# Rotary cross-attention followed by a routed, sign-weighted feed-forward layer

A Trainium2 kernel in raw Bass, and a series of changes to it. Each change is traced through the code, then its result is given.

The kernel walks numbered slots, one key/value head of one quarter of the tiles at a time. A slot may project the current head, run attention for the head of the slot before, pass a feed-forward tile and take in a tile for the next quarter. ScalarE and Pool split streamed weights into high and low parts, and TensorE forms six projections per slot in the three `chunk` PSUM banks. For rotary embedding ScalarE copies crossed halves of a bank into `swp`, and VectorE forms the cosine and sine products and their sum in `kT` or `qT`. Every engine runs its own instruction stream, ordered by semaphores, many of whose counts grow with `s.U`; with `KQ` = 5, `PROJ` = 6 and `CH` = 10, those factors turn a slot number into a count.

## The inputs

The reference program's inputs, by name, type and shape:

~~~text
x: float32 [32, 64, 512]
ctx_4096: float32 [32, 64, 512]
pos_BxS2: int32 [32, 64]
mask_BxSxS2_ik0: int32 [32, 64, 64]
L0_xattn_Wq: float32 [512, 4096]
L0_xattn_Wk: float32 [512, 1024]
L0_xattn_Wv: float32 [512, 1024]
L0_xattn_Wo: float32 [4096, 512]
L0_ffn_weight: float32 [512, 512]
L0_ffn_bias: float32 [512]
L0_ffn_gate_w: float32 [8, 512]
L0_ffn_in_channel_scale: float32 [8, 512]
L0_ffn_out_channel_scale: float32 [8, 512]
~~~

## The kernel

This version passes the check below. Parts that the changes do not touch are left out, as marked.

~~~python
import concourse.bass as bass
from concourse import mybir
from contextlib import ExitStack
F32 = mybir.dt.float32
F32R = mybir.dt.float32r
I32 = mybir.dt.int32
ALU = mybir.AluOpType
ACT = mybir.ActivationFunctionType
AX = mybir.AxisListType
def attention_ffn(nc, x, ctx_in, pos, mask, wq, wk, wv, wo, ffn_w, ffn_bias, gate_w, in_scale, out_scale,
                  rope, out):
    B, S, E = x.shape
    D = 128
    H, KVH = wq.shape[1] // D, wk.shape[1] // D
    HG = H // KVH
    NE = gate_w.shape[0]
    MAXPOS = rope.shape[0]
    P = 128
    EC = E // P
    QT = 4
    TILES = B * S // P
    PAIRS = TILES // QT
    BT = PAIRS * P
    SLOTS = QT * KVH
    KQ = 1 + HG
    PROJ = KQ + 1
    CH = PROJ + HG
    RING = 5
    WRING = 3
    TJ = 2
    DUOS = PAIRS // 2
    ROOT_SCALE = float(D) ** -0.25
    MASKED = -1.0e9
    EPS = 1e-5
    STREAM = [0, 1, 2, 3, 6, 4, 7, 5, 8, 9]
    PLACE = [STREAM.index(c) for c in range(CH)]
# ... lines 37 to 45 left out
    with stack:
        def sb(name, shape, dt=F32):
            return stack.enter_context(nc.sbuf_tensor(name, shape, dt))
        def sem(name):
            return stack.enter_context(nc.semaphore(name))
# ... lines 51 to 95 left out
        chunk = [stack.enter_context(nc.psum_tensor(f"chunk{i}", [P, 512], F32)) for i in range(3)]
        sc_ps, tr_ps, aux = (stack.enter_context(nc.psum_tensor(n, [P, 512], F32)) for n in ("sc_ps", "tr_ps", "aux"))
        o_both = stack.enter_context(nc.psum_tensor("o_ps", [P, 2, 512], F32))
        o_ps = [o_both[:, i, :] for i in range(2)]
        C_BANK, X_BANK = [aux, sc_ps, tr_ps, o_ps[0]], [chunk[0], chunk[2], o_ps[1], aux]
        ROWS_BANK, SGN_BANK, GATE_BANK = [sc_ps, tr_ps], [sc_ps, tr_ps, o_ps[0], aux], o_ps[1]
        x_first = [x_tile, f_tile, fT, y]
        class FfnBuffers:
            def __init__(self, stat, mv, var, rstd, bank, tile, tile_T, route, routeT, rexp, rmax, rsum, rrec, xs_hi, xs_lo, y):
                self.stat, self.mv, self.var, self.rstd = stat, mv, var, rstd
                self.bank, self.tile, self.tile_T = bank, tile, tile_T
                self.route, self.routeT, self.rexp = route, routeT, rexp
                self.rmax, self.rsum, self.rrec = rmax, rsum, rrec
                self.xs_hi, self.xs_lo, self.y = xs_hi, xs_lo, y
# ... lines 110 to 116 left out
                             xT_hi[:, p, 0:E], xT_lo[:, p, 0:E],
                             (cosT if p < 2 else sinT)[:, bass.ts(p % 2, E)]) for p in range(PAIRS)]
        OUT_BANK = [0, 1, 2, 0]
        PROJ_BANK = [1, 2, 0, 1, 2, 1]
        raw_in = [sem(f"raw_in{r}") for r in range(RING)]
        x_in, c_in, rows_in, mask_in, res_in = (sem(n) for n in ("x_in", "c_in", "rows_in", "mask_in", "res_in"))
        pos_in, gate_in, fw_in, sc_in, bias_in = (sem(n) for n in ("pos_in", "gate_in", "fw_in", "sc_in", "bias_in"))
        out_done = sem("out_done")
        c_first_in, x_first_in = ([sem(f"{n}{p}") for p in range(PAIRS)] for n in ("c_first_in", "x_first_in"))
        pos_first_ok, rows_first_in, route_ok = sem("pos_first_ok"), sem("rows_first_in"), sem("route_ok")
        waits_passed, ident_ok, zeros_ok, consts = (sem(n) for n in ("waits_passed", "ident_ok", "zeros_ok", "consts"))
        pos1, pos2, gate_tr, gate_ok = (sem(n) for n in ("pos1", "pos2", "gate_tr", "gate_ok"))
        fw_neg, fw_sgn, fw_tr, fw_ok, sc_hi, sc_lo = (sem(n) for n in ("fw_neg", "fw_sgn", "fw_tr", "fw_ok", "sc_hi", "sc_lo"))
        wsplit_hi, wsplit_lo = sem("wsplit_hi"), sem("wsplit_lo")
        proj_done, outproj_done = sem("proj_done"), sem("outproj_done")
        swapped, cos_done, sin_done, roped = sem("swapped"), sem("cos_done"), sem("sin_done"), sem("roped")
        vT_ok, v_tr, v_h, v_ok = sem("vT_ok"), sem("v_tr"), sem("v_h"), sem("v_ok")
        scores_done, masked, maxed = sem("scores_done"), sem("masked"), sem("maxed")
        exped, recd, probs_ok = sem("exped"), sem("recd"), sem("probs_ok")
        probs_tr, pT_h, pT_l = sem("probs_tr"), sem("pT_h"), sem("pT_l")
        pv_done, o_hi, o_lo, added, fill_ok = (sem(n) for n in ("pv_done", "o_hi", "o_lo", "added", "fill_ok"))
        pos_ok, rows_tr, rope_ok = sem("pos_ok"), sem("rows_tr"), sem("rope_ok")
        x_st1, x_st2, x_st3, x_st4, xn_ok = (sem(n) for n in ("x_st1", "x_st2", "x_st3", "x_st4", "xn_ok"))
        x_tr, x_hi, x_lo, c_tr, c_hi, c_lo = (sem(n) for n in ("x_tr", "x_hi", "x_lo", "c_tr", "c_hi", "c_lo"))
        f_st1, f_st2, f_st3, f_st4, fn_ok = (sem(n) for n in ("f_st1", "f_st2", "f_st3", "f_st4", "fn_ok"))
        fn_tr, fn_T, lg_done, rm_ok, re_ok, rr_ok = (sem(n) for n in ("fn_tr", "fn_T", "lg_done", "rm_ok", "re_ok", "rr_ok"))
        rt_ok, rt_tr, rt_hi, rt_lo = (sem(n) for n in ("rt_ok", "rt_tr", "rt_hi", "rt_lo"))
        isc_done, xs_ok, xs_h, xs_l, osc_done, osc_ok = (sem(n) for n in ("isc_done", "xs_ok", "xs_h", "xs_l", "osc_done", "osc_ok"))
        f_done, biased, y_mul, y_ok = (sem(n) for n in ("f_done", "biased", "y_mul", "y_ok"))
        LAST_STEPS = 8
        block = stack.enter_context(nc.Block())
# ... lines 148 to 164 left out
        def last_tile(p):
            return TILES - PAIRS + p, PAIRS + p, at_end[p]
# ... lines 167 to 177 left out
        def quarter(eng, slot, q, has_ffn, has_intake):
            first = isinstance(q, int) and q == 0
            slot(Slot(q, 0, False, has_intake and not first))
            slot(Slot(q, 1, False, has_intake and not first))
            with eng.Fori(TJ, TJ + PAIRS) as g:
                slot(Slot(q, g, has_ffn, first, has_intake))
            with eng.Fori(TJ + PAIRS, KVH) as g:
                slot(Slot(q, g, False, has_intake and not first))
        def tile_in(s, i):
            return (s.q + 1) * PAIRS + i, (1 - s.side) * PAIRS + i
        def jobs_of(s):
            i = s.g - TJ
            t = tile_in(s, i if s.residual else s.g if isinstance(s.g, int) else s.g - PAIRS) if s.intake else None
            f = ((s.q - 1) * PAIRS + i, (1 - s.side) * PAIRS + i) if s.ffn else None
            return t, f, tile_in(s, i) if s.residual else None
        def one(tile):
            return slice(tile, tile + 1) if isinstance(tile, int) else bass.ds(tile, 1)
        def span(start, n):
            return slice(start, start + n) if isinstance(start, int) else bass.ds(start, n)
        def row(buffer, tile):
            return buffer[:, one(tile), :].rearrange("p a n -> p (a n)")
        def row_of(dram, t):
            return dram[bass.ds(t, 1)].rearrange("a p n -> (a p) n")
        def by_chunk(bank):
            return bank[:, :].rearrange("p (c n) -> p c n", n=P)
        def flat(ap):
            return ap.rearrange("p c n -> p (c n)")
        def heads_of_o(p):
            return o_both[:, :, bass.ts(p % 2, HG * S)].rearrange("p b (h s) -> p b h s", h=HG)
        def rope_out(j):
            if j == 0:
                return kT[:, :], lambda ap: ap
            h = j - 1
            dst = qT[:, h // 2, :].rearrange("p (b a s) -> p b a s", a=2, s=S)[:, :, h % 2, :]
            return dst, lambda ap: ap.rearrange("p (b s) -> p b s", s=S)
        def flat2(buffer):
            return buffer[:, :, :].rearrange("p b n -> p (b n)")
        def wait_alone(eng, semaphore, count):
            eng.wait_ge(semaphore, count)
            eng.sem_inc(waits_passed, 1)
        @block.sync
        def _(sp):
            def load_tile(t):
                sp.wait_ge(c_tr, t)
                sp.dma_start(c_tile[:, :], row_of(ctx_t, t)).then_inc(c_in, 16)
                sp.wait_ge(x_tr, t)
                sp.dma_start(x_tile[:, :], row_of(x_t, t)).then_inc(x_in, 16)
            def load_weights(s):
                for n in range(CH):
# ... lines 227 to 240 left out
                    else:
                        sp.dma_start(raw[:, r, :], wo[bass.ts(grp * HG + (c - PROJ), D), :]).then_inc(raw_in[r], 16)
            def load_mask(q):
                for h in range(2):
                    sp.dma_start(msk[h * S:(h + 1) * S, :, :].rearrange("s n (b t) -> s n b t", b=2),
                                 mask_t[bass.ds(q * PAIRS, PAIRS)].rearrange("n s b t -> s n b t")).then_inc(mask_in, 16)
# ... lines 247 to 276 left out
        def _(pool):
            def gather_rows(dst, positions):
                return nc.gpsimd.indirect_dma_start(dst, None, rope, bass.IndirectOffsetOnAxis(ap=positions, axis=0))
            nc.gpsimd.memset(ident[:, :], 0.0).then_inc(ident_ok, 1)
            pool.wait_ge(ident_ok, 1)
            nc.gpsimd.affine_select(out=ident[:, :], in_=ident[:, :], compare_op=ALU.not_equal, fill=1.0,
                                    base=0, pattern=[[-1, P]], channel_multiplier=1).then_inc(ident_ok, 1)
            nc.gpsimd.memset(half[:, :], -0.5).then_inc(consts, 1)
            wait_alone(pool, pos_first_ok, 1)
            for p in range(PAIRS):
                gather_rows(rows_first[:, p, :], pos_first[:, p:p + 1]).then_inc(rows_first_in, 16)
            for zeros in (gate_raw[:, :], in_raw[:, :], out_raw, route[:, :]):
                nc.gpsimd.memset(zeros, 0.0).then_inc(zeros_ok, 1)
            pool.wait_ge(consts, 1)
            pool.wait_ge(x_st3, PAIRS)
            nc.gpsimd.tensor_tensor(s_rstd[:, :], s_var[:, :], half[:, :], ALU.pow).then_inc(x_st4, PAIRS)
            def split_lo(s, n):
                c = STREAM[n] if s.proj else PROJ + n
                pool.wait_ge(wsplit_hi, s.U * CH + n + 1)
                if c < PROJ:
                    hi, lo = flat(w_hi[:, c % WRING, :, :]), flat(w_lo[:, c % WRING, :, :])
                else:
                    hi, lo = wo_hi[:, c - PROJ, :], wo_lo[:, c - PROJ, :]
                nc.gpsimd.tensor_tensor(lo, raw[:, n % RING, :], hi.bitcast(F32), ALU.subtract).then_inc(wsplit_lo, 1)
            def gather(t):
                wait_alone(pool, pos_ok, t + 1)
                gather_rows(rows[:, :], pos_one[:, :]).then_inc(rows_in, 16)
            def x_root(t):
                pool.wait_ge(x_st3, t + 1)
                nc.gpsimd.tensor_tensor(x_rstd[:, :], x_var[:, :], half[:, 0:1], ALU.pow).then_inc(x_st4, 1)
            def f_root(f, b):
                pool.wait_ge(f_st3, f + 1)
                nc.gpsimd.tensor_tensor(b.rstd, b.var, half[:, 0:1], ALU.pow).then_inc(f_st4, 1)
            def add_bias(f, place):
                pool.wait_ge(fn_ok, f + 1)
                nc.gpsimd.tensor_tensor(row(acc, place), row(acc, place), bias_b[:, :], ALU.add).then_inc(biased, 1)
            def xs_lo_split(f, b):
                pool.wait_ge(xs_h, f + 1)
                nc.gpsimd.tensor_tensor(b.xs_lo, b.tile_T, b.xs_hi.bitcast(F32), ALU.subtract).then_inc(xs_l, 1)
            def add_residual(f, place, b):
                wait_alone(pool, y_mul, f + 1)
                nc.gpsimd.tensor_tensor(b.y, b.y, row(acc, place), ALU.add).then_inc(y_ok, 1)
            def slot(s):
                t, f, residual = jobs_of(s)
                if s.intake:
                    gather(t[0])
                    x_root(t[0])
                if s.ffn:
                    f_root(f[0], in_slot)
                if s.proj:
                    for n in range(3):
                        split_lo(s, n)
                if s.ffn:
                    add_bias(*f)
                if s.proj:
                    split_lo(s, 3)
                    split_lo(s, 4)
                if s.first_proj:
                    wait_alone(pool, rows_tr, PAIRS)
                    nc.gpsimd.memset(scores[:, :, :], MASKED).then_inc(fill_ok, 1)
                if s.proj:
                    split_lo(s, 5)
                    split_lo(s, 6)
                    split_lo(s, 7)
                if s.ffn:
                    xs_lo_split(f[0], in_slot)
                if s.proj:
                    split_lo(s, 8)
                    split_lo(s, 9)
                if s.ffn:
                    add_residual(*f, in_slot)
                if s.number == 1:
                    pool.wait_ge(bias_in, 16)
                if s.new_mask:
                    wait_alone(pool, exped, s.U * DUOS)
                    nc.gpsimd.memset(scores[:, :, :], MASKED).then_inc(fill_ok, 1)
                if s.number == SLOTS:
                    for n in range(HG):
                        split_lo(s, n)
            def last_step(s, step, p):
                f, place, b = last_tile(p)
                if step == 0 and p == 0:
                    wait_alone(pool, roped, SLOTS * KQ)
                    nc.gpsimd.memset(swp[:, 0, :], 0.0).then_inc(route_ok, 1)
                if step == 0:
                    f_root(f, b)
# ... lines 363 to 370 left out
        def _(act):
            def copy(dst, src):
                return nc.scalar.activation(dst, src, ACT.Copy)
            def scaled(dst, src):
                return nc.scalar.activation(dst, src, ACT.Copy, scale=ROOT_SCALE)
            def split_hi(s, n):
                c = STREAM[n] if s.proj else PROJ + n
                r = n % RING
                act.wait_ge(raw_in[r], 16 * ((CH // RING) * s.U + n // RING + 1))
                if c < PROJ:
                    if not (s.first_proj and c < WRING):
                        act.wait_ge(proj_done, s.U * PROJ + c - WRING + 1)
                    hi = flat(w_hi[:, c % WRING, :, :])
                else:
                    if s.wo:
                        act.wait_ge(outproj_done, (s.U - 1) * PAIRS)
                    hi = wo_hi[:, c - PROJ, :]
                copy(hi, raw[:, r, :]).then_inc(wsplit_hi, 1)
            def v_in_rows(s):
                act.wait_ge(v_tr, s.U)
                if not s.first_attn:
                    act.wait_ge(pv_done, (s.U - 1) * DUOS)
                copy(flat2(v_hi), tr_ps[:, :]).then_inc(v_h, 1)
            def exp_duo(s, d):
                n = (s.U - 1) * DUOS + d
                act.wait_ge(maxed, n + 1)
                if not s.first_attn:
                    act.wait_ge(probs_tr, n - 1)
                for k in range(8):
                    last = nc.scalar.activation(probs[:, d, bass.ts(k, S)], scores[:, 2 * d + k // 4, bass.ts(k % 4, S)], ACT.Exp,
                                                bias=neg_max[:, d, k:k + 1], accum_out=ssum[:, d, k:k + 1])
                last.then_inc(exped, 1)
            def pT_hi_split(s, d):
                n = (s.U - 1) * DUOS + d
                act.wait_ge(probs_tr, n + 1)
                if not (s.first_attn and d == 0):
                    act.wait_ge(pv_done, n)
                copy(flat2(pT_hi), tr_ps[:, :]).then_inc(pT_h, 1)
            def out_hi(s, p):
                act.wait_ge(pv_done, (s.U - 1) * DUOS + p // 2 + 1)
                if not s.first_attn:
                    act.wait_ge(outproj_done, (s.U - 2) * PAIRS + p + 1)
                copy(oT_hi[:, p, :, :].rearrange("p h (b s) -> p b h s", b=2), heads_of_o(p)).then_inc(o_hi, 1)
            def swap(s, j):
                bank = chunk[PROJ_BANK[j]]
                act.wait_ge(proj_done, s.U * PROJ + j + 1)
                if j >= 2:
                    act.wait_ge(roped, s.U * KQ + j - 1)
                elif not s.first_proj:
                    act.wait_ge(roped, s.U * KQ - j)
                b = swp[:, j % 2, :]
                copy(b[0:D // 2, :], bank[D // 2:D, :])
                copy(b[D // 2:D, :], bank[0:D // 2, :]).then_inc(swapped, 1)
            def v_out(s):
                act.wait_ge(proj_done, (s.U + 1) * PROJ)
                if s.first_proj:
                    act.wait_ge(sc_lo, 2)
                else:
                    act.wait_ge(v_tr, s.U)
                copy(vT[:, :], chunk[PROJ_BANK[PROJ - 1]][:, :]).then_inc(vT_ok, 1)
            def c_split(t, place):
                act.wait_ge(c_tr, t + 1)
                copy(cT_hi[:, :, span(place * P, P)], by_chunk(aux)).then_inc(c_hi, 1)
            def rope_tables(t, place):
                act.wait_ge(rows_tr, t + 1)
                scaled(cosT[:, span(place * P, P)], aux[:, 0:P])
                scaled(sinT[:, span(place * P, P)], aux[:, P:2 * P]).then_inc(rope_ok, 1)
            def x_split(t, place):
                act.wait_ge(x_tr, t + 1)
                copy(xT_hi[:, :, span(place * P, P)], by_chunk(aux)).then_inc(x_hi, 1)
            def f_transposed(f, b):
                act.wait_ge(fn_tr, f + 1)
                copy(b.tile_T, b.bank).then_inc(fn_T, 1)
            def router_exp(f, b):
                act.wait_ge(rm_ok, f + 1)
                nc.scalar.activation(b.rexp, b.bank[:, 0:NE], ACT.Exp, bias=b.rmax, accum_out=b.rsum).then_inc(re_ok, 1)
            def route_hi(f, b):
                act.wait_ge(rt_tr, f + 1)
                copy(b.routeT, b.bank[:, 0:P]).then_inc(rt_hi, 1)
            def xs_split(f, b):
                act.wait_ge(xs_ok, f + 1)
                copy(b.xs_hi, b.tile_T).then_inc(xs_h, 1)
            def out_scales(f, b):
                act.wait_ge(osc_done, f + 1)
                if b is in_slot:
                    act.wait_ge(out_done, 16 * (f + 1))
                copy(b.y, b.bank).then_inc(osc_ok, 1)
            def store(f, b):
                act.wait_ge(y_ok, f + 1)
                nc.scalar.dma_start(row_of(out_t, f), b.y).then_inc(out_done, 16)
            def load_residual(t, place):
                nc.scalar.dma_start(row(acc, place), row_of(x_t, t)).then_inc(res_in, 16)
            def slot(s):
# ... lines 464 to 472 left out
                    exp_duo(s, 0)
                if s.proj:
                    split_hi(s, 2)
                if s.intake:
                    rope_tables(*t)
                if s.ffn:
                    f_transposed(f[0], in_slot)
                if s.attn:
                    exp_duo(s, 1)
                if s.intake:
                    x_split(*t)
                if s.attn:
                    pT_hi_split(s, 0)
                if s.ffn:
                    router_exp(f[0], in_slot)
                if s.proj:
                    swap(s, 0)
                if s.attn:
                    pT_hi_split(s, 1)
                if s.number == SLOTS:
                    for n in range(HG):
                        split_hi(s, n)
                if s.proj:
                    split_hi(s, 3)
                    split_hi(s, 4)
                if s.attn:
                    out_hi(s, 0)
                    out_hi(s, 1)
                if s.proj:
                    swap(s, 1)
                if s.ffn:
                    route_hi(f[0], in_slot)
                if s.proj:
                    split_hi(s, 5)
                    split_hi(s, 6)
                if s.attn:
                    out_hi(s, 2)
                    out_hi(s, 3)
                if s.proj:
                    swap(s, 2)
                    split_hi(s, 7)
                if s.first_proj:
                    ffn_constants()
                if s.ffn:
                    xs_split(f[0], in_slot)
                    out_scales(f[0], in_slot)
                if s.proj:
                    swap(s, 3)
                    split_hi(s, 8)
                    split_hi(s, 9)
                if s.proj:
                    swap(s, 4)
                    v_out(s)
                if s.ffn:
                    store(f[0], in_slot)
                if s.residual:
                    load_residual(*residual)
            def last_step(s, step, p):
                f, _, b = last_tile(p)
                piece = [None, f_transposed, router_exp, route_hi, xs_split, out_scales, None, store][step]
                if piece:
                    piece(f, b)
            def ffn_constants():
                act.wait_ge(gate_tr, 1)
                copy(gateT[:, :, :], by_chunk(GATE_BANK)[:, :, 0:NE]).then_inc(gate_ok, 1)
                act.wait_ge(sc_in, 16 * 6)
                copy(in_sc[:, :], in_raw[:, :]).then_inc(sc_hi, 1)
                copy(out_sc[:, :], out_raw).then_inc(sc_hi, 1)
                for c in range(EC):
                    act.wait_ge(fw_tr, c + 1)
                    copy(sgnT[:, c, :], SGN_BANK[c][:, :]).then_inc(fw_ok, 1)
            def first_quarter():
                for p in range(PAIRS):
                    act.wait_ge(c_tr, p + 1)
                    copy(cT_hi[:, :, bass.ts(p, P)], by_chunk(C_BANK[p])).then_inc(c_hi, 1)
                split_hi(first_slot, 0)
                for p in range(PAIRS):
                    act.wait_ge(x_tr, p + 1)
                    copy(xT_hi[:, :, bass.ts(p, P)], by_chunk(X_BANK[p])).then_inc(x_hi, 1)
                split_hi(first_slot, 1)
                for i in range(PAIRS // 2):
                    act.wait_ge(rows_tr, 2 * i + 2)
                    scaled(cosT[:, bass.ts(i, 2 * P)], ROWS_BANK[i][:, 0:2 * P])
                    scaled(sinT[:, bass.ts(i, 2 * P)], ROWS_BANK[i][:, 2 * P:4 * P]).then_inc(rope_ok, 2)
            for p in range(PAIRS):
                nc.scalar.dma_start(acc[:, p, :], row_of(x_t, p)).then_inc(x_first_in[p], 16)
# ... lines 559 to 564 left out
        def _(dve):
            def lo_of(dst, src, hi):
                return nc.vector.tensor_tensor(dst, src, hi.bitcast(F32), ALU.subtract)
            def add_out(s, p):
                dve.wait_ge(outproj_done, (s.U - 2) * PAIRS + p + 1)
                a = row(acc, s.wo_side * PAIRS + p)
                nc.vector.tensor_tensor(a, chunk[OUT_BANK[p]][:, :], a, ALU.add).then_inc(added, 1)
            def soft_a(s, d):
                n = (s.U - 1) * DUOS + d
# ... lines 574 to 585 left out
            def soft_b(s, d):
                n = (s.U - 1) * DUOS + d
                e = probs[:, d, :].rearrange("p (k t) -> p k t", t=S)
                dve.wait_ge(exped, n + 1)
                nc.vector.reciprocal(srec[:, d, :], ssum[:, d, :]).then_inc(recd, 1)
                dve.wait_ge(recd, n + 1)
                nc.vector.tensor_tensor(e, e, srec[:, d, :].unsqueeze(2).to_broadcast([P, 8, S]),
                                        ALU.mult).then_inc(probs_ok, 1)
            def v_lo_split(s):
                dve.wait_ge(v_h, s.U)
                lo_of(flat2(v_lo), tr_ps[:, :],
                      flat2(v_hi)).then_inc(v_ok, 1)
            def pT_lo_split(s, d):
                dve.wait_ge(pT_h, (s.U - 1) * DUOS + d + 1)
                lo_of(flat2(pT_lo), tr_ps[:, :], flat2(pT_hi)).then_inc(pT_l, 1)
            def out_lo(s, p):
                dve.wait_ge(o_hi, (s.U - 1) * PAIRS + p // 2 * 2 + 2)
                lo_of(oT_lo[:, p, :, :].rearrange("p h (b s) -> p b h s", b=2), heads_of_o(p),
                      oT_hi[:, p, :, :].rearrange("p h (b s) -> p b h s", b=2)).then_inc(o_lo, 1)
            def rotate(s, j):
                k = j % 2
                here = span(s.side * BT, BT)
                dst, by_batch = rope_out(j)
                if s.attn and j == 0:
                    dve.wait_ge(scores_done, s.U * DUOS)
                dve.wait_ge(swapped, s.U * KQ + j + 1)
                nc.vector.tensor_tensor(dst, by_batch(chunk[PROJ_BANK[j]][:, :]), by_batch(cosT[:, here]), ALU.mult).then_inc(cos_done, 1)
                nc.vector.tensor_tensor(swp[:, k, :], swp[:, k, :], sinT[:, here], ALU.mult).then_inc(sin_done, 1)
                dve.wait_ge(cos_done, s.U * KQ + j + 1)
                dve.wait_ge(sin_done, s.U * KQ + j + 1)
                nc.vector.tensor_tensor(dst, dst, by_batch(swp[:, k, :]), ALU.add).then_inc(roped, 1)
            def pick_positions(t):
                dve.wait_ge(rows_tr, t)
                nc.vector.tensor_scalar(pos_one[:, :], pos_f[:, one(t)], 0.0, float(MAXPOS - 1), ALU.max, ALU.min).then_inc(pos_ok, 1)
            def tile_stats(src, stat, mv, var, st1, st2, st3, n):
                nc.vector.bn_stats(stat, src).then_inc(st1, 1)
                wait_alone(dve, st1, n + 1)
                nc.vector.bn_aggr(mv, stat).then_inc(st2, 1)
                dve.wait_ge(st2, n + 1)
                nc.vector.tensor_scalar(var, mv[:, 1:2], EPS, None, ALU.add).then_inc(st3, 1)
            def x_stats(t):
                dve.wait_ge(x_in, 16 * (t - PAIRS + 1))
                tile_stats(x_tile[:, :], x_stat[:, :], x_mv[:, :], x_var[:, :], x_st1, x_st2, x_st3, t)
            def x_norm(t):
                dve.wait_ge(x_st4, t + 1)
                nc.vector.tensor_scalar(x_tile[:, :], x_tile[:, :], x_mv[:, 0:1], x_rstd[:, :],
                                        ALU.subtract, ALU.mult).then_inc(xn_ok, 1)
            def c_lo_split(t, place):
                dve.wait_ge(c_hi, t + 1)
                lo_of(cT_lo[:, :, span(place * P, P)], by_chunk(aux), cT_hi[:, :, span(place * P, P)]).then_inc(c_lo, 1)
            def x_lo_split(t, place):
                dve.wait_ge(x_hi, t + 1)
                lo_of(xT_lo[:, :, span(place * P, P)], by_chunk(aux), xT_hi[:, :, span(place * P, P)]).then_inc(x_lo, 1)
            def f_stats(f, place, b):
                tile_stats(row(acc, place), b.stat, b.mv, b.var, f_st1, f_st2, f_st3, f)
            def f_norm(f, place, b):
                dve.wait_ge(f_st4, f + 1)
                nc.vector.tensor_scalar(b.tile, row(acc, place), b.mv[:, 0:1], b.rstd,
                                        ALU.subtract, ALU.mult).then_inc(fn_ok, 1)
            def router_max(f, b):
                dve.wait_ge(lg_done, f + 1)
                nc.vector.tensor_reduce(b.rmax, b.bank[:, 0:NE], AX.X, ALU.max, negate=True).then_inc(rm_ok, 1)
            def routing(f, b):
                dve.wait_ge(re_ok, f + 1)
                nc.vector.reciprocal(b.rrec, b.rsum).then_inc(rr_ok, 1)
                dve.wait_ge(rr_ok, f + 1)
                nc.vector.tensor_scalar(b.route[:, 0:96].rearrange("p (a n) -> p a n", n=32)[:, :, 0:NE],
                                        b.rexp.unsqueeze(1).to_broadcast([P, 3, NE]), b.rrec, None,
                                        ALU.mult).then_inc(rt_ok, 1)
            def route_lo(f, b):
                dve.wait_ge(rt_hi, f + 1)
                lo_of(b.routeT[64:96, :], b.bank[64:96, 0:P], b.routeT[64:96, :]).then_inc(rt_lo, 1)
            def scale_in(f, b):
                dve.wait_ge(isc_done, f + 1)
                nc.vector.tensor_tensor(b.tile_T, b.bank, b.tile_T, ALU.mult).then_inc(xs_ok, 1)
            def finish(f, b):
                dve.wait_ge(f_done, f + 1)
                dve.wait_ge(osc_ok, f + 1)
                nc.vector.tensor_tensor(b.y, b.bank, b.y, ALU.mult).then_inc(y_mul, 1)
            def slot(s):
                t, f, residual = jobs_of(s)
# ... lines 667 to 750 left out
            def first_positions():
                dve.wait_ge(pos_in, 16)
                nc.vector.tensor_copy(pos_f[:, :], pos_i[:, :]).then_inc(pos1, 1)
                dve.wait_ge(pos1, 1)
                nc.vector.tensor_scalar(pos_w[:, :], pos_f[:, :], 0.0, float(MAXPOS), ALU.is_lt, ALU.mult).then_inc(pos2, 1)
                dve.wait_ge(pos2, 1)
                nc.vector.tensor_tensor(pos_f[:, :], pos_f[:, :], pos_w[:, :], ALU.add).then_inc(pos1, 1)
                dve.wait_ge(pos1, 2)
                nc.vector.tensor_scalar(pos_first[:, :], pos_f[:, 0:PAIRS], 0.0, float(MAXPOS - 1),
                                        ALU.max, ALU.min).then_inc(pos_first_ok, 1)
                dve.sem_inc(pos_ok, PAIRS)
            def first_quarter():
                for p in range(PAIRS):
# ... lines 764 to 766 left out
                    here = bass.ts(p, P)
                    lo_of(cT_lo[:, :, here], by_chunk(C_BANK[p]), cT_hi[:, :, here]).then_inc(c_lo, 1)
                for p in range(PAIRS):
                    dve.wait_ge(x_st1, p + 1)
                    nc.vector.bn_aggr(s_mv[:, p, :], s_stat[:, p, :]).then_inc(x_st2, 1)
                dve.wait_ge(x_st2, PAIRS)
                nc.vector.tensor_scalar(s_var[:, :].unsqueeze(2), s_mv[:, :, 1:2], EPS, None, ALU.add).then_inc(x_st3, PAIRS)
                dve.wait_ge(x_st4, PAIRS)
                for p in range(PAIRS):
                    nc.vector.tensor_scalar(x_first[p][:, :], acc[:, p, :], s_mv[:, p, 0:1], s_rstd[:, p:p + 1],
                                            ALU.subtract, ALU.mult).then_inc(xn_ok, 1)
                for p in range(PAIRS):
                    dve.wait_ge(x_hi, p + 1)
                    here = bass.ts(p, P)
                    lo_of(xT_lo[:, :, here], by_chunk(X_BANK[p]), xT_hi[:, :, here]).then_inc(x_lo, 1)
            def ffn_constants():
                dve.wait_ge(fw_in, 16)
                for c in range(EC):
                    if c > 0:
                        dve.wait_ge(fw_sgn, c)
                    nc.vector.tensor_scalar(sign_scratch, fw[:, c, :], 0.0, None, ALU.is_lt).then_inc(fw_neg, 1)
                    dve.wait_ge(fw_neg, c + 1)
                    nc.vector.scalar_tensor_tensor(fw[:, c, :], fw[:, c, :], 0.0, sign_scratch,
                                                   ALU.is_gt, ALU.subtract).then_inc(fw_sgn, 1)
            def scales_lo():
                dve.wait_ge(sc_hi, 2)
                lo_of(in_sc[32:64, :], in_raw[32:64, :], in_sc[32:64, :]).then_inc(sc_lo, 1)
                lo_of(out_sc[32:64, :], out_raw[32:64, :], out_sc[32:64, :]).then_inc(sc_lo, 1)
# ... lines 795 to 798 left out
        def _(pe):
            def transpose(dst, src):
                return nc.tensor.transpose(dst, src, ident[:, :])
            def transpose_tile(bank, src):
                for c in range(EC):
                    last = transpose(bank[:, bass.ts(c, P)], src[:, bass.ts(c, P)])
                return last
            def split_products(bank, operands):
                last, n = None, len(operands)
                for i, (a_hi, a_lo, b_hi, b_lo) in enumerate(operands):
                    nc.tensor.matmul(bank, a_hi, b_hi, start=i == 0, stop=False)
                    nc.tensor.matmul(bank, a_hi, b_lo, start=False, stop=False)
                    last = nc.tensor.matmul(bank, a_lo, b_hi, start=False, stop=i == n - 1)
                return last
            def out_proj(s, p):
# ... lines 814 to 818 left out
                elif p == 0:
                    pe.wait_ge(cos_done, (s.U - 1) * KQ + 3)
                elif p == 1:
                    pe.wait_ge(vT_ok, s.U)
                else:
                    pe.wait_ge(cos_done, (s.U - 1) * KQ + 5)
                if p == 0:
                    pe.wait_ge(wsplit_lo, SLOTS * CH + HG if s.after_last else s.U * CH)
# ... lines 827 to 830 left out
            def v_rows(s):
                pe.wait_ge(vT_ok, s.U)
                if not s.first_attn:
                    pe.wait_ge(pT_l, (s.U - 1) * DUOS)
                for p in range(PAIRS):
                    last = transpose(tr_ps[:, bass.ts(p, D)], vT[:, bass.ts(p, P)])
                last.then_inc(v_tr, 1)
            def scores_of(s, d):
                n = (s.U - 1) * DUOS + d
                pe.wait_ge(roped, s.U * KQ)
                if not (s.first_attn and d == 0):
                    pe.wait_ge(masked, n)
                for p in (2 * d, 2 * d + 1):
                    for hp in range(HG // 2):
                        for b in range(2):
                            at, place = 2 * p + b, 4 * (p % 2) + 2 * hp + b
                            for a in range(2):
                                queries = slice(at * P + a * S, at * P + (a + 1) * S)
                                last = nc.tensor.matmul(sc_ps[a * S:(a + 1) * S, bass.ts(place, S)],
                                                        qT[:, hp, queries], kT[:, bass.ts(at, S)], start=True, stop=True)
                last.then_inc(scores_done, 1)
            def probs_T(s, d):
                n = (s.U - 1) * DUOS + d
                pe.wait_ge(probs_ok, n + 1)
                if d == 0:
                    pe.wait_ge(v_ok, s.U)
                else:
                    pe.wait_ge(pT_l, n)
                for k in range(4):
                    last = transpose(tr_ps[:, bass.ts(k, P)], probs[:, d, bass.ts(k, P)])
                last.then_inc(probs_tr, 1)
            def values(s, d):
                n = (s.U - 1) * DUOS + d
# ... lines 864 to 866 left out
                for i in range(2):
                    for k, (v, probs_of) in enumerate(((v_hi, pT_hi), (v_hi, pT_lo), (v_lo, pT_hi))):
                        for b in range(2):
                            keys = slice(b * S, (b + 1) * S)
                            last = nc.tensor.matmul(o_both[:, b, bass.ts(i, HG * S)], v[keys, 2 * d + i, :], probs_of[keys, i, :],
                                                    start=k == 0, stop=k == 2)
                last.then_inc(pv_done, 1)
            def project(s, j):
                if s.first_proj and j < 2:
# ... lines 876 to 880 left out
                elif j == 1 and not s.first_proj:
                    pe.wait_ge(cos_done, s.U * KQ)
                elif j == 2 and not s.first_proj:
                    pe.wait_ge(cos_done, (s.U - 1) * KQ + 3)
                elif j >= 3:
                    pe.wait_ge(cos_done, s.U * KQ + [1, 2, 4][j - 3])
                pe.wait_ge(wsplit_lo, s.U * CH + PLACE[j] + 1)
                src_hi, src_lo = (xT_hi, xT_lo) if 0 < j < PROJ - 1 else (cT_hi, cT_lo)
                here = span(s.side * BT, BT)
                split_products(chunk[PROJ_BANK[j]][:, :],
                               [(w_hi[:, j % WRING, c, :], w_lo[:, j % WRING, c, :], src_hi[:, c, here], src_lo[:, c, here])
                                for c in range(EC)]).then_inc(proj_done, 1)
            def t_context(t):
                pe.wait_ge(c_in, 16 * (t - PAIRS + 1))
                transpose_tile(aux, c_tile).then_inc(c_tr, 1)
            def t_rows(t):
                pe.wait_ge(c_lo, t + 1)
                pe.wait_ge(rows_in, 16 * (t - PAIRS + 1))
                transpose(aux[:, 0:P], rows[:, 0:P])
                transpose(aux[:, P:2 * P], rows[:, P:2 * P]).then_inc(rows_tr, 1)
            def t_x(t):
                pe.wait_ge(rope_ok, t + 1)
                pe.wait_ge(xn_ok, t + 1)
                transpose_tile(aux, x_tile).then_inc(x_tr, 1)
            def t_f(f, b):
                pe.wait_ge(fn_ok, f + 1)
                transpose_tile(b.bank, b.tile).then_inc(fn_tr, 1)
            def t_logits(f, b):
                pe.wait_ge(fn_T, f + 1)
                for c in range(EC):
                    last = nc.tensor.matmul(b.bank[:, 0:NE], b.tile_T[:, bass.ts(c, P)], gateT[:, c, :],
                                            start=c == 0, stop=c == EC - 1)
                last.then_inc(lg_done, 1)
            def t_route(f, b):
                pe.wait_ge(rt_ok, f + 1)
                transpose(b.bank[:, 0:P], b.route).then_inc(rt_tr, 1)
            def t_in_scales(f, b):
                pe.wait_ge(rt_lo, f + 1)
                for c in range(EC):
                    last = nc.tensor.matmul(b.bank[:, bass.ts(c, P)], in_sc[:, bass.ts(c, P)], b.routeT,
                                            start=True, stop=True)
                last.then_inc(isc_done, 1)
            def t_out_scales(f, b):
                pe.wait_ge(xs_ok, f + 1)
                nc.tensor.matmul(b.bank, b.routeT, out_sc[:, :], start=True, stop=True).then_inc(osc_done, 1)
            def t_product(f, b):
                pe.wait_ge(osc_ok, f + 1)
                pe.wait_ge(xs_l, f + 1)
                for c in range(EC):
                    nc.tensor.matmul(b.bank, b.xs_hi[:, bass.ts(c, P)], sgnT[:, c, :], start=c == 0, stop=False)
                    last = nc.tensor.matmul(b.bank, b.xs_lo[:, bass.ts(c, P)], sgnT[:, c, :],
                                            start=False, stop=c == EC - 1)
                last.then_inc(f_done, 1)
# ... lines 934 to 991 left out
            def last_step(s, step, p):
                f, _, b = last_tile(p)
                if step == 0:
                    out_proj(s, p)
                elif step < 7:
                    [t_f, t_logits, t_route, t_in_scales, t_out_scales, t_product][step - 1](f, b)
# ... lines 998 to 1014 left out
            def ffn_constants():
                pe.wait_ge(x_lo, PAIRS)
                pe.wait_ge(rope_ok, PAIRS)
                pe.wait_ge(gate_in, 16)
                transpose_tile(GATE_BANK, gate_raw).then_inc(gate_tr, 1)
                pe.wait_ge(fw_sgn, EC)
                for c in range(EC):
                    for o in range(EC):
                        last = transpose(SGN_BANK[c][:, bass.ts(o, P)], fw[:, o, bass.ts(c, P)])
                    last.then_inc(fw_tr, 1)
            first_quarter()
            run_slots(pe, slot, last_step)
_INS = ["x", "ctx_4096", "pos_BxS2", "mask_BxSxS2_ik0", "L0_xattn_Wq", "L0_xattn_Wk", "L0_xattn_Wv", "L0_xattn_Wo",
        "L0_ffn_weight", "L0_ffn_bias", "L0_ffn_gate_w", "L0_ffn_in_channel_scale", "L0_ffn_out_channel_scale"]
def rope_table(positions=512, dim=128, theta=10000.0):
    import numpy as np
    inv = (1.0 / np.float32(theta) ** (np.arange(0, dim, 2, dtype=np.float32) / np.float32(dim))).astype(np.float32)
    angle = np.arange(positions, dtype=np.float32)[:, None] * inv[None, :]
    c, s = np.cos(angle), np.sin(angle)
    return np.concatenate([c, c, -s, s], axis=1).astype(np.float32)
def kernel(**inputs):
# ... lines 1036 to 1041 left out
    args = [nc.dram_tensor(n, a.shape, mybir.dt.from_np(a.dtype), kind="ExternalInput").ap() for n, a in arrays.items()]
    shape = arrays["in_x"].shape
    args.append(nc.dram_tensor("result", shape, F32, kind="ExternalOutput").ap())
# ... lines 1045 to 1048 left out
~~~

## The check

Each version is built for the chip and then run in the instruction-level simulator with its race detector on. The run must end, and the outputs must be finite and agree with the reference within bounds. A version can fail by a data race (a PSUM bank conflict among them), a semaphore race, a deadlock, NaN or inf, wrong values, a read of memory that it has not written, or a refusal by the build. The simulator fills memory that was never written with NaN and refuses most reads of bytes that still belong to an earlier tile.

## Change 1, to the kernel above

This one passes the check and is taken as given; some later changes start from it.

~~~diff
--- before.py
+++ after.py
@@ -298,6 +298,11 @@
                 else:
                     hi, lo = wo_hi[:, c - PROJ, :], wo_lo[:, c - PROJ, :]
                 nc.gpsimd.tensor_tensor(lo, raw[:, n % RING, :], hi.bitcast(F32), ALU.subtract).then_inc(wsplit_lo, 1)
+            def rope_sum(s, j):
+                pool.wait_ge(sin_done, s.U * KQ + j + 1)
+                pool.wait_ge(cos_done, s.U * KQ + j + 1)
+                dst, by_batch = rope_out(j)
+                nc.gpsimd.tensor_tensor(dst, dst, by_batch(swp[:, j % 2, :]), ALU.add).then_inc(roped, 1)
             def gather(t):
                 wait_alone(pool, pos_ok, t + 1)
                 gather_rows(rows[:, :], pos_one[:, :]).then_inc(rows_in, 16)
~~~

## Change 2, on top of change 1

~~~diff
--- before.py
+++ after.py
@@ -129,7 +129,7 @@
         fw_neg, fw_sgn, fw_tr, fw_ok, sc_hi, sc_lo = (sem(n) for n in ("fw_neg", "fw_sgn", "fw_tr", "fw_ok", "sc_hi", "sc_lo"))
         wsplit_hi, wsplit_lo = sem("wsplit_hi"), sem("wsplit_lo")
         proj_done, outproj_done = sem("proj_done"), sem("outproj_done")
-        swapped, cos_done, sin_done, roped = sem("swapped"), sem("cos_done"), sem("sin_done"), sem("roped")
+        cos_done, sin_done, roped = sem("cos_done"), sem("sin_done"), sem("roped")
         vT_ok, v_tr, v_h, v_ok = sem("vT_ok"), sem("v_tr"), sem("v_h"), sem("v_ok")
         scores_done, masked, maxed = sem("scores_done"), sem("masked"), sem("maxed")
         exped, recd, probs_ok = sem("exped"), sem("recd"), sem("probs_ok")
@@ -340,14 +340,19 @@
                     wait_alone(pool, rows_tr, PAIRS)
                     nc.gpsimd.memset(scores[:, :, :], MASKED).then_inc(fill_ok, 1)
                 if s.proj:
+                    rope_sum(s, 0)
                     split_lo(s, 5)
                     split_lo(s, 6)
+                    rope_sum(s, 1)
                     split_lo(s, 7)
+                    rope_sum(s, 2)
                 if s.ffn:
                     xs_lo_split(f[0], in_slot)
                 if s.proj:
                     split_lo(s, 8)
+                    rope_sum(s, 3)
                     split_lo(s, 9)
+                    rope_sum(s, 4)
                 if s.ffn:
                     add_residual(*f, in_slot)
                 if s.number == 1:
@@ -416,16 +421,6 @@
                 if not s.first_attn:
                     act.wait_ge(outproj_done, (s.U - 2) * PAIRS + p + 1)
                 copy(oT_hi[:, p, :, :].rearrange("p h (b s) -> p b h s", b=2), heads_of_o(p)).then_inc(o_hi, 1)
-            def swap(s, j):
-                bank = chunk[PROJ_BANK[j]]
-                act.wait_ge(proj_done, s.U * PROJ + j + 1)
-                if j >= 2:
-                    act.wait_ge(roped, s.U * KQ + j - 1)
-                elif not s.first_proj:
-                    act.wait_ge(roped, s.U * KQ - j)
-                b = swp[:, j % 2, :]
-                copy(b[0:D // 2, :], bank[D // 2:D, :])
-                copy(b[D // 2:D, :], bank[0:D // 2, :]).then_inc(swapped, 1)
             def v_out(s):
                 act.wait_ge(proj_done, (s.U + 1) * PROJ)
                 if s.first_proj:
@@ -490,8 +485,6 @@
                     pT_hi_split(s, 0)
                 if s.ffn:
                     router_exp(f[0], in_slot)
-                if s.proj:
-                    swap(s, 0)
                 if s.attn:
                     pT_hi_split(s, 1)
                 if s.number == SLOTS:
@@ -503,8 +496,6 @@
                 if s.attn:
                     out_hi(s, 0)
                     out_hi(s, 1)
-                if s.proj:
-                    swap(s, 1)
                 if s.ffn:
                     route_hi(f[0], in_slot)
                 if s.proj:
@@ -514,7 +505,6 @@
                     out_hi(s, 2)
                     out_hi(s, 3)
                 if s.proj:
-                    swap(s, 2)
                     split_hi(s, 7)
                 if s.first_proj:
                     ffn_constants()
@@ -522,11 +512,8 @@
                     xs_split(f[0], in_slot)
                     out_scales(f[0], in_slot)
                 if s.proj:
-                    swap(s, 3)
                     split_hi(s, 8)
                     split_hi(s, 9)
-                if s.proj:
-                    swap(s, 4)
                     v_out(s)
                 if s.ffn:
                     store(f[0], in_slot)
@@ -613,12 +600,16 @@
                 dst, by_batch = rope_out(j)
                 if s.attn and j == 0:
                     dve.wait_ge(scores_done, s.U * DUOS)
-                dve.wait_ge(swapped, s.U * KQ + j + 1)
-                nc.vector.tensor_tensor(dst, by_batch(chunk[PROJ_BANK[j]][:, :]), by_batch(cosT[:, here]), ALU.mult).then_inc(cos_done, 1)
-                nc.vector.tensor_tensor(swp[:, k, :], swp[:, k, :], sinT[:, here], ALU.mult).then_inc(sin_done, 1)
-                dve.wait_ge(cos_done, s.U * KQ + j + 1)
-                dve.wait_ge(sin_done, s.U * KQ + j + 1)
-                nc.vector.tensor_tensor(dst, dst, by_batch(swp[:, k, :]), ALU.add).then_inc(roped, 1)
+                bank = chunk[PROJ_BANK[j]]
+                dve.wait_ge(proj_done, s.U * PROJ + j + 1)
+                if j >= 2:
+                    dve.wait_ge(roped, s.U * KQ + j - 1)
+                elif not s.first_proj:
+                    dve.wait_ge(roped, s.U * KQ - j)
+                for to, of in ((slice(0, D // 2), slice(D // 2, D)), (slice(D // 2, D), slice(0, D // 2))):
+                    last = nc.vector.tensor_tensor(swp[to, k, :], bank[of, :], sinT[to, here], ALU.mult)
+                last.then_inc(sin_done, 1)
+                nc.vector.tensor_tensor(dst, by_batch(bank[:, :]), by_batch(cosT[:, here]), ALU.mult).then_inc(cos_done, 1)
             def pick_positions(t):
                 dve.wait_ge(rows_tr, t)
                 nc.vector.tensor_scalar(pos_one[:, :], pos_f[:, one(t)], 0.0, float(MAXPOS - 1), ALU.max, ALU.min).then_inc(pos_ok, 1)
~~~

The change removes `swap` and `swapped`, has `rotate` multiply crossed halves of the bank by `sinT` into `swp`, and calls `rope_sum` on Pool. Two things are to be checked: whether each read of `sinT` and `cosT` in `rotate` is ordered after the ScalarE copies that fill them, and whether Pool's order of `rope_sum` and `split_lo` lets every wait be met.

In the first slot `rotate(s, 0)` reads `sinT[to, here]` over columns 0 to 511. ACT fills them in `first_quarter` with two copies of 256 columns that raise `rope_ok` to 4; they stand after the four `x_hi` copies and `split_hi(first_slot, 1)`. In the version it starts from, the `swapped` wait put DVE behind `swap`, which follows those copies on ACT's FIFO queue. The diff deletes that wait. In front of the read now stands `proj_done` >= 1. `project(s, 0)` takes `cT_hi` and `cT_lo`, and its `wsplit_lo` >= 1 reaches back to `split_hi(first_slot, 0)`; DVE's own `x_hi` >= 4 reaches the last x copy. Both precede the `sinT` copies on ACT, and the `roped` branches are skipped here.

On Pool, `rope_sum(s, 0)` to `rope_sum(s, 3)` need `wsplit_lo` 1 to 4 and `rope_sum(s, 4)` needs 6, all given by earlier `split_lo` calls. That order can be met. The first sine product, however, can read `sinT` while ACT is still filling it.

Verdict: it fails with a data race.

Result: the version failed with a data race.

~~~text
RaceCondition: Single-core race (core 0)
READ(sinT) without proper synchronization with prior op WRITE(sinT) which is Activation instruction #16, but this READ is only synchronized with Activation instructions through #13.
Prior Instruction I-1931 : ACT Activation out=[dt.float32@sinT_set:[[1024, 128], [1, 256]]] in=[dt.float32@sc_ps_set+256:[[512, 128], [1, 256]], 0, 0.29730177875068026, 0] func=ActivationFunctionType.Copy  update:S[rope_ok]+=2
Current Instruction I-3571 : DVE TensorTensor wait:S[proj_done]>=1 out=[dt.float32@swp_set:[[1024, 64], [1, 512]]] in=[dt.float32@chunk1_set+32768:[[512, 64], [1, 512]], dt.float32@sinT_set:[[1024, 64], [1, 512]]] op=AluOpType.mult 
~~~

## Change 3, to the kernel above

~~~diff
--- before.py
+++ after.py
@@ -517,11 +517,8 @@
                     xs_split(f[0], in_slot)
                     out_scales(f[0], in_slot)
                 if s.proj:
-                    swap(s, 3)
                     split_hi(s, 8)
                     split_hi(s, 9)
-                if s.proj:
-                    swap(s, 4)
                     v_out(s)
                 if s.ffn:
                     store(f[0], in_slot)
@@ -608,12 +605,18 @@
                 dst, by_batch = rope_out(j)
                 if s.attn and j == 0:
                     dve.wait_ge(scores_done, s.U * DUOS)
-                dve.wait_ge(swapped, s.U * KQ + j + 1)
-                nc.vector.tensor_tensor(dst, by_batch(chunk[PROJ_BANK[j]][:, :]), by_batch(cosT[:, here]), ALU.mult).then_inc(cos_done, 1)
-                nc.vector.tensor_tensor(swp[:, k, :], swp[:, k, :], sinT[:, here], ALU.mult).then_inc(sin_done, 1)
-                dve.wait_ge(cos_done, s.U * KQ + j + 1)
-                dve.wait_ge(sin_done, s.U * KQ + j + 1)
-                nc.vector.tensor_tensor(dst, dst, by_batch(swp[:, k, :]), ALU.add).then_inc(roped, 1)
+                bank = chunk[PROJ_BANK[j]]
+                dve.wait_ge(proj_done, s.U * PROJ + j + 1)
+                if s.first_proj:
+                    dve.wait_ge(rope_ok, PAIRS)
+                if j >= 2:
+                    dve.wait_ge(roped, s.U * KQ + j - 1)
+                elif not s.first_proj:
+                    dve.wait_ge(roped, s.U * KQ - j)
+                for to, of in ((slice(0, D // 2), slice(D // 2, D)), (slice(D // 2, D), slice(0, D // 2))):
+                    last = nc.vector.tensor_tensor(swp[to, k, :], bank[of, :], sinT[to, here], ALU.mult)
+                last.then_inc(sin_done, 1)
+                nc.vector.tensor_tensor(dst, by_batch(bank[:, :]), by_batch(cosT[:, here]), ALU.mult).then_inc(cos_done, 1)
             def pick_positions(t):
                 dve.wait_ge(rows_tr, t)
                 nc.vector.tensor_scalar(pos_one[:, :], pos_f[:, one(t)], 0.0, float(MAXPOS - 1), ALU.max, ALU.min).then_inc(pos_ok, 1)
~~~

The change drops the calls `swap(s, 3)` and `swap(s, 4)`, and makes `rotate` form both products from the PSUM bank without the final add. Two things are to be checked: whether `roped` reaches every count that is waited for, and whether all writes to `swp` by `swap` and `rotate` are ordered against each other.

The deleted add in `rotate` carried `.then_inc(roped, 1)`. In the first slot `swap(s, 2)` and `rotate(s, 2)` both wait for `roped` >= 1, and `scores_of` later waits for 5. The diff removes the increment that fed these counts, which is a fault, but heads 0 and 1 of this slot wait on no `roped`, so another fault comes first.

ACT still calls `swap(s, 0)`. After `proj_done` >= 1 its first copy reads `chunk[1]`, partitions 64 to 127, into `swp[0:64, 0, :]`. `rotate(s, 0)` waits for the same `proj_done` >= 1 and for `rope_ok` >= 4, which ACT raises in `first_quarter`, ahead of `swap`. Its first product reads the same partitions of `chunk[1]` and writes the same part of `swp`. The `swapped` wait that separated the two engines is deleted. The Trainium skill's "PSUM — Partial Sum Buffer" says two engines on one bank and quadrant at once collide, reads included. ACT and DVE therefore meet unordered on `chunk[1]`, and again on `swp`.

Verdict: it fails with a data race.

Result: the version failed with a data race.

~~~text
PsumBankConflict: PSUM bank conflict (core 0): DVE READ(chunk1) and the earlier Activation READ(chunk1) both use PSUM bank 1, partitions 64-95, and nothing orders them: the earlier instruction is Activation instruction #20 and engine DVE is only synchronized with Activation instructions through #18. Two engines may not access one 2048-byte PSUM bank within the same 32-partition quadrant at the same time, reads included and whether or not their bytes overlap (here partitions 64-127 on Activation and 64-127 on DVE): the bank is one single-ported RAM per partition and the hardware does not arbitrate. On trn2 the NEFF runs to completion and NRT reports TRAINIUM_NC_ERROR_TYPE_PSUM_COLLISION (NRT_EXEC_COMPLETED_WITH_ERR, code 1004), a colliding read can return corrupted data and a colliding Activation or DVE write is mostly dropped; measured for every pairing of a PE write, an Activation read or write and a DVE read or write in one block, clean across quadrants and across banks. Order the two with a semaphore wait, or put them on different banks. (neuron-cc's scheduler fences such pairs, in a pass concourse does not run; Tile serializes the accesses to each PSUM bank.)
[cut]
~~~

## Change 4, on top of change 1

~~~diff
--- before.py
+++ after.py
@@ -300,7 +300,6 @@
                 nc.gpsimd.tensor_tensor(lo, raw[:, n % RING, :], hi.bitcast(F32), ALU.subtract).then_inc(wsplit_lo, 1)
             def rope_sum(s, j):
                 pool.wait_ge(sin_done, s.U * KQ + j + 1)
-                pool.wait_ge(cos_done, s.U * KQ + j + 1)
                 dst, by_batch = rope_out(j)
                 nc.gpsimd.tensor_tensor(dst, dst, by_batch(swp[:, j % 2, :]), ALU.add).then_inc(roped, 1)
             def gather(t):
@@ -340,14 +339,19 @@
                     wait_alone(pool, rows_tr, PAIRS)
                     nc.gpsimd.memset(scores[:, :, :], MASKED).then_inc(fill_ok, 1)
                 if s.proj:
+                    rope_sum(s, 0)
                     split_lo(s, 5)
                     split_lo(s, 6)
+                    rope_sum(s, 1)
                     split_lo(s, 7)
+                    rope_sum(s, 2)
                 if s.ffn:
                     xs_lo_split(f[0], in_slot)
                 if s.proj:
                     split_lo(s, 8)
+                    rope_sum(s, 3)
                     split_lo(s, 9)
+                    rope_sum(s, 4)
                 if s.ffn:
                     add_residual(*f, in_slot)
                 if s.number == 1:
@@ -616,9 +620,6 @@
                 dve.wait_ge(swapped, s.U * KQ + j + 1)
                 nc.vector.tensor_tensor(dst, by_batch(chunk[PROJ_BANK[j]][:, :]), by_batch(cosT[:, here]), ALU.mult).then_inc(cos_done, 1)
                 nc.vector.tensor_tensor(swp[:, k, :], swp[:, k, :], sinT[:, here], ALU.mult).then_inc(sin_done, 1)
-                dve.wait_ge(cos_done, s.U * KQ + j + 1)
-                dve.wait_ge(sin_done, s.U * KQ + j + 1)
-                nc.vector.tensor_tensor(dst, dst, by_batch(swp[:, k, :]), ALU.add).then_inc(roped, 1)
             def pick_positions(t):
                 dve.wait_ge(rows_tr, t)
                 nc.vector.tensor_scalar(pos_one[:, :], pos_f[:, one(t)], 0.0, float(MAXPOS - 1), ALU.max, ALU.min).then_inc(pos_ok, 1)
~~~

The change moves the final rope add from `rotate` to Pool calls of `rope_sum`, and drops that function's wait on `cos_done`. Two things are to be checked: whether the wait on `sin_done` also orders the cosine product in `dst` before Pool's add, and whether the places of `rope_sum` in Pool's `slot` let the `roped` waits in `swap` be met.

`rotate(s, j)` issues the cosine product into `dst` and then the sine product into `swp[:, k, :]`, whose attached increment raises `sin_done`. The Trainium skill's "PSUM — Partial Sum Buffer" states that the VectorE queue is strict FIFO and that an attached update fires on completion. Both products pass through one pipe, cosine first, so `sin_done` >= `s.U * KQ + j + 1` covers both operands of Pool's add. The next head's cosine product goes to other bytes, since `rope_out` selects `kT` or a part of `qT` set by `h // 2` and `h % 2`.

`swap(s, 0)` and `swap(s, 1)` wait for adds of the slot before; `swap` 2, 3 and 4 wait for this slot's first one, two and three. `rope_sum(s, 0)` stands before `split_lo(s, 5)`, `rope_sum(s, 1)` before `split_lo(s, 7)`, `rope_sum(s, 2)` before `split_lo(s, 8)`. ACT's `split_hi` 5, 7 and 8 follow `swap` 1, 2 and 3. The projections behind the five adds need `wsplit_lo` 1, 2, 3, 4 and 6, the last from `split_lo(s, 5)`, ahead of `rope_sum(s, 4)`. Every count comes from earlier Pool work.

Verdict: it passes the check.

Result: the version passed the check.

## Change 5, on top of change 4

~~~diff
--- before.py
+++ after.py
@@ -129,7 +129,7 @@
         fw_neg, fw_sgn, fw_tr, fw_ok, sc_hi, sc_lo = (sem(n) for n in ("fw_neg", "fw_sgn", "fw_tr", "fw_ok", "sc_hi", "sc_lo"))
         wsplit_hi, wsplit_lo = sem("wsplit_hi"), sem("wsplit_lo")
         proj_done, outproj_done = sem("proj_done"), sem("outproj_done")
-        swapped, cos_done, sin_done, roped = sem("swapped"), sem("cos_done"), sem("sin_done"), sem("roped")
+        cos_done, sin_done, roped = sem("cos_done"), sem("sin_done"), sem("roped")
         vT_ok, v_tr, v_h, v_ok = sem("vT_ok"), sem("v_tr"), sem("v_h"), sem("v_ok")
         scores_done, masked, maxed = sem("scores_done"), sem("masked"), sem("maxed")
         exped, recd, probs_ok = sem("exped"), sem("recd"), sem("probs_ok")
@@ -300,6 +300,7 @@
                 nc.gpsimd.tensor_tensor(lo, raw[:, n % RING, :], hi.bitcast(F32), ALU.subtract).then_inc(wsplit_lo, 1)
             def rope_sum(s, j):
                 pool.wait_ge(sin_done, s.U * KQ + j + 1)
+                pool.wait_ge(cos_done, s.U * KQ + j + 1)
                 dst, by_batch = rope_out(j)
                 nc.gpsimd.tensor_tensor(dst, dst, by_batch(swp[:, j % 2, :]), ALU.add).then_inc(roped, 1)
             def gather(t):
@@ -420,16 +421,6 @@
                 if not s.first_attn:
                     act.wait_ge(outproj_done, (s.U - 2) * PAIRS + p + 1)
                 copy(oT_hi[:, p, :, :].rearrange("p h (b s) -> p b h s", b=2), heads_of_o(p)).then_inc(o_hi, 1)
-            def swap(s, j):
-                bank = chunk[PROJ_BANK[j]]
-                act.wait_ge(proj_done, s.U * PROJ + j + 1)
-                if j >= 2:
-                    act.wait_ge(roped, s.U * KQ + j - 1)
-                elif not s.first_proj:
-                    act.wait_ge(roped, s.U * KQ - j)
-                b = swp[:, j % 2, :]
-                copy(b[0:D // 2, :], bank[D // 2:D, :])
-                copy(b[D // 2:D, :], bank[0:D // 2, :]).then_inc(swapped, 1)
             def v_out(s):
                 act.wait_ge(proj_done, (s.U + 1) * PROJ)
                 if s.first_proj:
@@ -494,8 +485,6 @@
                     pT_hi_split(s, 0)
                 if s.ffn:
                     router_exp(f[0], in_slot)
-                if s.proj:
-                    swap(s, 0)
                 if s.attn:
                     pT_hi_split(s, 1)
                 if s.number == SLOTS:
@@ -507,8 +496,6 @@
                 if s.attn:
                     out_hi(s, 0)
                     out_hi(s, 1)
-                if s.proj:
-                    swap(s, 1)
                 if s.ffn:
                     route_hi(f[0], in_slot)
                 if s.proj:
@@ -518,7 +505,6 @@
                     out_hi(s, 2)
                     out_hi(s, 3)
                 if s.proj:
-                    swap(s, 2)
                     split_hi(s, 7)
                 if s.first_proj:
                     ffn_constants()
@@ -526,11 +512,8 @@
                     xs_split(f[0], in_slot)
                     out_scales(f[0], in_slot)
                 if s.proj:
-                    swap(s, 3)
                     split_hi(s, 8)
                     split_hi(s, 9)
-                if s.proj:
-                    swap(s, 4)
                     v_out(s)
                 if s.ffn:
                     store(f[0], in_slot)
@@ -617,9 +600,18 @@
                 dst, by_batch = rope_out(j)
                 if s.attn and j == 0:
                     dve.wait_ge(scores_done, s.U * DUOS)
-                dve.wait_ge(swapped, s.U * KQ + j + 1)
-                nc.vector.tensor_tensor(dst, by_batch(chunk[PROJ_BANK[j]][:, :]), by_batch(cosT[:, here]), ALU.mult).then_inc(cos_done, 1)
-                nc.vector.tensor_tensor(swp[:, k, :], swp[:, k, :], sinT[:, here], ALU.mult).then_inc(sin_done, 1)
+                bank = chunk[PROJ_BANK[j]]
+                dve.wait_ge(proj_done, s.U * PROJ + j + 1)
+                if s.first_proj:
+                    dve.wait_ge(rope_ok, PAIRS)
+                if j >= 2:
+                    dve.wait_ge(roped, s.U * KQ + j - 1)
+                elif not s.first_proj:
+                    dve.wait_ge(roped, s.U * KQ - j)
+                for to, of in ((slice(0, D // 2), slice(D // 2, D)), (slice(D // 2, D), slice(0, D // 2))):
+                    last = nc.vector.tensor_tensor(swp[to, k, :], bank[of, :], sinT[to, here], ALU.mult)
+                last.then_inc(sin_done, 1)
+                nc.vector.tensor_tensor(dst, by_batch(bank[:, :]), by_batch(cosT[:, here]), ALU.mult).then_inc(cos_done, 1)
             def pick_positions(t):
                 dve.wait_ge(rows_tr, t)
                 nc.vector.tensor_scalar(pos_one[:, :], pos_f[:, one(t)], 0.0, float(MAXPOS - 1), ALU.max, ALU.min).then_inc(pos_ok, 1)
~~~

The change removes `swap`, has `rotate` read crossed bank halves directly with a first-slot wait on `rope_ok`, and restores the `cos_done` wait in `rope_sum`. Two things are to be checked: whether `rope_tables` writes and `rotate` reads of `sinT` and `cosT` are ordered in every slot, and whether `cos_done` releases a `chunk` bank only after both sine products have read it.

`rotate` reads columns `span(s.side * BT, BT)`, while `tile_in` gives `rope_tables` the place `(1 - s.side) * PAIRS + i`, in the other 512-column half. In the first slot `rope_ok` >= 4 equals ACT's two increments of 2. For a later half, DVE's `x_lo_split` waits for `x_hi` >= t + 1; that copy needs `x_tr`, and `t_x` waits for `rope_ok` >= t + 1. For reuse, `rope_tables` needs `rows_tr`, and `t_rows` needs `c_lo` >= t + 1 from DVE's `c_lo_split`, behind the former slot's `rotate` on a FIFO queue. Both directions are ordered.

The sine products write `swp` from partitions 0 and 64, and the cosine product, last, writes `dst` from partition 0. The Trainium skill's "VectorE: DVE Perf Modes" says an instruction whose output starts in another quadrant than the last output into the same memory waits until every earlier Vector instruction has finished. `cos_done` thus follows all three bank reads. `project` 3, 4 and 5 wait for heads 0, 1 and 3, the last users of banks 1, 2 and 1. The `roped` waits protect `swp`, and Pool issues each awaited add ahead.

Verdict: it passes the check.

Result: the version passed the check.

## Change 6, on top of change 4

~~~diff
--- before.py
+++ after.py
@@ -300,6 +300,7 @@
                 nc.gpsimd.tensor_tensor(lo, raw[:, n % RING, :], hi.bitcast(F32), ALU.subtract).then_inc(wsplit_lo, 1)
             def rope_sum(s, j):
                 pool.wait_ge(sin_done, s.U * KQ + j + 1)
+                pool.wait_ge(cos_done, s.U * KQ + j + 1)
                 dst, by_batch = rope_out(j)
                 nc.gpsimd.tensor_tensor(dst, dst, by_batch(swp[:, j % 2, :]), ALU.add).then_inc(roped, 1)
             def gather(t):
@@ -420,16 +421,6 @@
                 if not s.first_attn:
                     act.wait_ge(outproj_done, (s.U - 2) * PAIRS + p + 1)
                 copy(oT_hi[:, p, :, :].rearrange("p h (b s) -> p b h s", b=2), heads_of_o(p)).then_inc(o_hi, 1)
-            def swap(s, j):
-                bank = chunk[PROJ_BANK[j]]
-                act.wait_ge(proj_done, s.U * PROJ + j + 1)
-                if j >= 2:
-                    act.wait_ge(roped, s.U * KQ + j - 1)
-                elif not s.first_proj:
-                    act.wait_ge(roped, s.U * KQ - j)
-                b = swp[:, j % 2, :]
-                copy(b[0:D // 2, :], bank[D // 2:D, :])
-                copy(b[D // 2:D, :], bank[0:D // 2, :]).then_inc(swapped, 1)
             def v_out(s):
                 act.wait_ge(proj_done, (s.U + 1) * PROJ)
                 if s.first_proj:
@@ -494,8 +485,6 @@
                     pT_hi_split(s, 0)
                 if s.ffn:
                     router_exp(f[0], in_slot)
-                if s.proj:
-                    swap(s, 0)
                 if s.attn:
                     pT_hi_split(s, 1)
                 if s.number == SLOTS:
@@ -507,8 +496,6 @@
                 if s.attn:
                     out_hi(s, 0)
                     out_hi(s, 1)
-                if s.proj:
-                    swap(s, 1)
                 if s.ffn:
                     route_hi(f[0], in_slot)
                 if s.proj:
@@ -518,7 +505,6 @@
                     out_hi(s, 2)
                     out_hi(s, 3)
                 if s.proj:
-                    swap(s, 2)
                     split_hi(s, 7)
                 if s.first_proj:
                     ffn_constants()
@@ -526,11 +512,8 @@
                     xs_split(f[0], in_slot)
                     out_scales(f[0], in_slot)
                 if s.proj:
-                    swap(s, 3)
                     split_hi(s, 8)
                     split_hi(s, 9)
-                if s.proj:
-                    swap(s, 4)
                     v_out(s)
                 if s.ffn:
                     store(f[0], in_slot)
@@ -617,9 +600,18 @@
                 dst, by_batch = rope_out(j)
                 if s.attn and j == 0:
                     dve.wait_ge(scores_done, s.U * DUOS)
-                dve.wait_ge(swapped, s.U * KQ + j + 1)
-                nc.vector.tensor_tensor(dst, by_batch(chunk[PROJ_BANK[j]][:, :]), by_batch(cosT[:, here]), ALU.mult).then_inc(cos_done, 1)
-                nc.vector.tensor_tensor(swp[:, k, :], swp[:, k, :], sinT[:, here], ALU.mult).then_inc(sin_done, 1)
+                bank = chunk[PROJ_BANK[j]]
+                dve.wait_ge(proj_done, s.U * PROJ + j + 1)
+                if s.first_proj:
+                    dve.wait_ge(rope_ok, PAIRS)
+                if j >= 2:
+                    dve.wait_ge(roped, s.U * KQ + j - 1)
+                elif not s.first_proj:
+                    dve.wait_ge(roped, s.U * KQ - j)
+                for to, of in ((slice(0, D // 2), slice(D // 2, D)), (slice(D // 2, D), slice(0, D // 2))):
+                    last = nc.vector.tensor_tensor(swp[to, k, :], bank[of, :], sinT[to, here], ALU.mult)
+                last.then_inc(sin_done, 1)
+                nc.vector.tensor_tensor(dst, by_batch(bank[:, :]), by_batch(cosT[:, here]), ALU.mult).then_inc(cos_done, 1)
             def pick_positions(t):
                 dve.wait_ge(rows_tr, t)
                 nc.vector.tensor_scalar(pos_one[:, :], pos_f[:, one(t)], 0.0, float(MAXPOS - 1), ALU.max, ALU.min).then_inc(pos_ok, 1)
~~~

The change takes the half-swap off ScalarE, lets `rotate` form the sine products straight from PSUM after a first-slot wait on `rope_ok`, and makes `rope_sum` wait on `cos_done` too. Two things are to be checked: whether `cos_done` frees a `chunk` bank only after all reads by `rotate`, and whether `sinT` and `cosT` accesses by `rope_tables` and `rotate` stay ordered.

Each `rotate` issues two sine products, from `bank[64:128]` and `bank[0:64]`, and then the cosine product from the whole bank, which raises `cos_done`. The second sine output starts in quadrant 2 and the cosine output in quadrant 0; that change makes the Vector engine hold the cosine product until every earlier Vector instruction has finished. `project(s, 3)` takes `chunk[1]` after count 1 of the slot, `project(s, 4)` takes `chunk[2]` after count 2 and `project(s, 5)` takes `chunk[1]` after count 4. `out_proj` at p = 0 waits for count 3 of the slot before, the head in `chunk[0]`. Each of these banks is free of `rotate`'s reads when taken.

ACT's `rope_tables` writes the half at `(1 - s.side) * PAIRS`, and `rotate` reads the half at `s.side * BT`. The first slot's `rope_ok` >= 4 covers both pairs of `scaled` copies. Later, `t_x` waits for `rope_ok` >= t + 1 before `x_tr`, which `x_split` needs before the `x_hi` that DVE's `x_lo_split` awaits. An overwrite waits for `rows_tr`, whose transposes need `c_lo` from DVE, queued after the former slot's reads. Accesses are ordered both ways.

Verdict: it passes the check.

Result: the version passed the check.
